# A change to a kernel

A Trainium2 kernel in raw Bass. Each change is traced through the code before it is run; then its result is given, and at the end why.

## The inputs

From the reference program:

~~~python
kernel_name = 'mk_flamingo_gated_d1_seqx_r4_4e9aef'
~~~

The reference program's inputs, by name, type and shape:

~~~text
x: float32 [8, 256, 256]
ctx_1024: float32 [8, 256, 256]
g_xattn: float32 [1]
g_ffn: float32 [1]
L0_xattn_Wq: float32 [256, 256]
L0_xattn_bq: float32 [256]
L0_xattn_Wk: float32 [256, 256]
L0_xattn_bk: float32 [256]
L0_xattn_Wv: float32 [256, 256]
L0_xattn_bv: float32 [256]
L0_xattn_Wo: float32 [256, 256]
L0_xattn_bo: float32 [256]
L0_ffn_cn_w1: float32 [256, 256]
L0_ffn_cn_b1: float32 [256]
L0_ffn_cn_w2: float32 [256, 128]
L0_ffn_cn_b2: float32 [128]
L0_ffn_cn_w3: float32 [128, 64]
L0_ffn_cn_b3: float32 [64]
L0_ffn_cn_w4: float32 [64, 1]
L0_ffn_cn_b4: float32 [1]
L0_ffn_gc_w1: float32 [256, 128]
L0_ffn_gc_b1: float32 [128]
L0_ffn_gc_w2: float32 [128, 64]
L0_ffn_gc_b2: float32 [64]
L0_ffn_gc_w3: float32 [64, 1]
L0_ffn_gc_b3: float32 [1]
L0_ffn_adaptive_range: float32 [1]
~~~

## The kernel

This version passes the check below. Parts that the changes do not touch are left out, as marked.

~~~python
import concourse.bass as bass
from concourse import mybir
from contextlib import ExitStack
FP32 = mybir.dt.float32
F32R = mybir.dt.float32r
ALU = mybir.AluOpType
ACT = mybir.ActivationFunctionType
AX = mybir.AxisListType
P = 128
B, S, D = 8, 256, 256
H = 16
DK = D // H
C = D // P
TC = S // P
HC = H // C
G = H // 4
SLOT = 32
# ... lines 18 to 23 stand in the diff
MAX_STORED = 16 * C
CYCLES = 3
# ... lines 26 to 28 left out
N2 = 2 * S
# ... lines 30 to 33 left out
class At:
    def __init__(self, base):
        self.base, self.u, self.ring = base, base % 2, base % RING
    def n(self):
        return self.base
    def back(self, n):
        return At(self.base - n)
    def count(self, per, more):
        return per * self.base + more
    def count_of_parity(self, per):
        return per * (self.base // 2 + 1)
    def count_stacked(self, o):
        uses = self.base // RING
        return STACKED * (uses + 1) + (16 * uses if o == 0 else 0)
class Step:
    def __init__(self, base):
        self.base = base
    def batch(self, stage):
        lag = STAGES.index(stage)
        if not 0 <= self.base - lag < B:
            return None
        return At(self.base - lag)
# ... lines 56 to 58 left out
def build(nc, x, ctx_in, g_xattn, g_ffn, wq, bq, wk, bk, wv, bv, wo, bo,
          w1, b1, w2, b2, w3, b3, w4, b4, gw1, gb1, gw2, gb2, gw3, gb3, arange, out):
    with ExitStack() as stack:
        def sb(name, shape, dt=FP32):
            return stack.enter_context(nc.sbuf_tensor(name, shape, dt))
        def sem(name):
            return stack.enter_context(nc.semaphore(name))
# ... lines 66 to 69 left out
        k_st = [place(f"k_st{u}", 2 * u + 1, [P, HC, S], F32R) for u in range(RING)]
# ... lines 71 to 74 left out
        ident = sb("ident", [P, P])
        ones = sb("ones", [P, P])
# ... lines 77 to 79 left out
        wkv_hi, wkv_lo = (sb(f"wkv_{part}", [P, 2, C, D], F32R) for part in ("hi", "lo"))
        wqo = sb("wqo", [P, 2, C, D])
# ... lines 82 to 91 left out
        bqk = sb("bqk", [P, 2, C])
        bv_col = sb("bv_col", [P, C])
# ... lines 94 to 107 left out
        x_t = sb("x_t", [P, C, S])
# ... lines 109 to 112 left out
        ct_hi, ct_lo = (sb(f"ct_{part}", [P, 2, C, S], F32R) for part in ("hi", "lo"))
        q_hi = sb("q_hi", [P, 2, C, S], F32R)
        q_lo = sb("q_lo", [P, 2, C, S], F32R)
        k_hi = sb("k_hi", [P, 2, C, S], F32R)
        k_lo = sb("k_lo", [P, 2, C, S], F32R)
# ... lines 118 to 123 left out
        o_n = sb("o_n", [P, TC, D])
        x_b = sb("x_b", [P, TC, D])
        x2n = sb("x2n", [P, TC, D])
# ... lines 127 to 130 left out
        x2 = sb("x2", [P, B, TC, D])
# ... lines 132 to 160 left out
        bank = [stack.enter_context(nc.psum_tensor(f"bank{i}", [P, 512], FP32)) for i in range(8)]
        st_bank, s1_bank, pv_bank, misc = bank[0:2], bank[2:4], bank[4], bank[5:8]
# ... lines 163 to 173 left out
        sem_of = {n: sem(n) for n in names}
        x_loaded = [sem(f"x_loaded{n}") for n in range(B)]
        c_loaded = [sem(f"c_loaded{u}") for u in range(2)]
        stacked = [[sem(f"stacked{u}{o}") for o in range(C)] for u in range(RING)]
        max_stored = [sem(f"max_stored{half}") for half in range(2)]
        weight_in = [sem(f"weight_in{i}") for i in range(4)]
        k_ones = [sem(f"k_ones{u}") for u in range(RING)]
# ... lines 181 to 186 stand in the diff
         prep_done, gates_ready, w4_zeroed, ones_done, v_zeroed, v_ones, aggr_done, rstd_added, rstd_done, xn_done,
         c_tp_ready, ct_hi_done, x_tp_ready, x_t_copied,
         k_ready, k_hi_done, k_lo_done, q_ready, q_hi_done, q_lo_done, v_ready, v_done,
# ... lines 190 to 193 left out
         x_hi_done, x_parts_done, uv_ready, uv_done, mixed_done, xr_done, tw_done, gl_ready, gl_done, base_done,
          signs_done, w_lo_done, ct_lo_done, bv_repeated, wo_bv_ready, wo_bv_added, out_scaled, coefficients_done, w1_split) = [sem_of[n] for n in names]
# ... lines 196 to 201 left out
        def bank_of(use):
            return next(m for m in range(3) if any(u[0] == use for u in USES[m]))
        def free_bank(pe, st, use):
            m = bank_of(use)
            order = USES[m]
            i = [u[0] for u in order].index(use)
            for back in range(1, 3 * len(order)):
                name, stage, signal, per, more = order[(i - back) % len(order)]
                at = Step(st.base + (i - back) // len(order)).batch(stage)
                if at is not None:
                    pe.wait_ge(signal, at.count(per, more))
                    break
# ... lines 214 to 219 stand in the diff
            return misc[2] if n < TP else uv_bank[n % 2]
        weight_bank = [pv_bank, misc[0], pv_bank, misc[0]]
        def weight_columns(part, w):
            return part[:, w // 2, :, :].rearrange("p c n -> p (c n)")
# ... lines 224 to 230 left out
        def _(sp):
            def load(at):
                sp.dma_start(x_in[:, at.n(), :, :],
                             x[at.n(), :, :].rearrange("(t p) d -> p t d", p=P)).then_inc(x_loaded[at.base], 16)
                if at.base >= 2:
                    sp.wait_ge(c_tp_ready, at.back(2).count(1, 1))
                sp.dma_start(c_in[:, at.u, :, :],
                             ctx_in[at.n(), :, :].rearrange("(t p) d -> p t d", p=P)).then_inc(c_loaded[at.u], 16)
            def stack_part(at, stack, i, part, o):
                sp.dma_start(stack[at.ring][i:P:PARTS, o * HC // 2:(o + 1) * HC // 2, :].bitcast(FP32),
                             part[:, at.u, o, :].bitcast(FP32)).then_inc(stacked[at.ring][o], 16)
            def stack_queries(at, blocks):
                if 0 in blocks:
                    if at.base < RING:
                        sp.wait_ge(q_zeroed[at.ring], 1)
                    else:
# ... lines 247 to 268 stand in the diff
                sp.wait_ge(max_t_copied, at.count(2, half + 1))
                for i in range(2):
                    sp.dma_start(q_st[at.ring][MAX_ROWS[i]:P:GROUP_ROWS, half * (HC // 2):(half + 1) * (HC // 2), :].bitcast(FP32),
                                 max_t[half][i * HC * TC:(i + 1) * HC * TC, :].bitcast(FP32)).then_inc(max_stored[half], 16)
            load(At(0))
            for i, bias in enumerate((bq, bk)):
                for c in range(C):
                    sp.dma_start(bqk[:, i, c:c + 1], bias.rearrange("(o h c r a) -> o c r h a", o=C, c=C, r=DK, a=1)[c],
                                 allow_slow_non_contiguous=True).then_inc(bias_in, 16)
            for c in range(C):
                sp.dma_start(bv_col[:, c:c + 1], bv[c * P:(c + 1) * P].rearrange("(p a) -> p a", a=1),
                             allow_slow_non_contiguous=True).then_inc(bias_in, 16)
            load(At(1))
            for w, i in ((wv, 2), (wo, 3)):
                sp.dma_start(w_raw[:, i, :, :], w.rearrange("(c p) i -> p c i", p=P)).then_inc(weight_in[i], 16)
            def load_params():
                sp.dma_start(w1_sb[:, :, :], w1.rearrange("(c p) i -> p c i", p=P)).then_inc(params_in, 16)
                sp.dma_start(w2_sb[:, :, :], w2.rearrange("(c p) i -> p c i", p=P)).then_inc(params_in, 16)
                sp.dma_start(w3_sb[:, :], w3).then_inc(params_in, 16)
                sp.dma_start(gw1_sb[:, :, :], gw1.rearrange("(c p) i -> p c i", p=P)).then_inc(params_in, 16)
                sp.dma_start(gw2_sb[:, :], gw2).then_inc(params_in, 16)
# ... lines 290 to 293 left out
            def step(st):
# ... lines 295 to 298 left out
                if st.base == 1:
                    stack_queries(At(1), (0,))
                    stack_keys(At(1), (0,))
                    store_max(b, 0)
# ... lines 303 to 305 left out
                if a:
                    if a.base + 2 < B:
# ... lines 308 to 326 stand in the diff
            pool.wait_ge(ident_done, 1)
            nc.gpsimd.affine_select(out=ident[:, :], in_=ident[:, :], compare_op=ALU.not_equal, fill=1.0,
# ... lines 329 to 331 left out
            pool.wait_ge(half_neg_done, 2)
            nc.gpsimd.memset(q_st[0][:, :, :].bitcast(FP32), 0.0).then_inc(q_zeroed[0], 1)
# ... lines 334 to 346 stand in the diff
                nc.gpsimd.memset(w4_col[:, :], 0.0).then_inc(w4_zeroed, 1)
                pool.wait_ge(w4_zeroed, 1)
# ... lines 349 to 366 left out
            def scale_of(mean_var, aggr_done, sums, dst, at, added, done):
# ... lines 368 to 370 left out
                nc.gpsimd.tensor_tensor(dst, sums[:, :], half_neg[:, :], ALU.pow).then_inc(done, 1)
# ... lines 372 to 382 left out
            def residual(d):
# ... lines 384 to 386 left out
                for t in range(TC):
                    nc.gpsimd.tensor_tensor(x_b[:, t, :], x_in[:, d.n(), t, :], bo_bc[:, :], ALU.add).then_inc(xb_done, 1)
# ... lines 389 to 399 left out
            def unfold(b):
# ... lines 401 to 406 left out
                for to, of, factor in ((0, 2, 1.0), (1, 3, -1.0), (2, 0, -1.0), (3, 1, 1.0)):
                    last = nc.gpsimd.tensor_scalar(tw[:, b, :, to * Q:(to + 1) * Q], xr[:, b, :, of * Q:(of + 1) * Q],
                                                   factor, None, ALU.mult)
                last.then_inc(tw_done, 1)
            def step(st):
                a, d = st.batch("A"), st.batch("D")
                if d:
                    residual(d)
# ... lines 415 to 420 stand in the diff
                    normalize_input(n)
                if d:
# ... lines 423 to 435 stand in the diff
            unfold(1)
            output_scale(last)
# ... lines 438 to 443 left out
            nc.gpsimd.tensor_scalar(tw[:, b, t, :], tw[:, b, t, :], factor(b, 2, t), None, ALU.mult).then_inc(part_scaled, 1)
            pool.wait_ge(part_scaled, 2)
            nc.gpsimd.tensor_tensor(x2[:, b, t, :], x2[:, b, t, :], tw[:, b, t, :], ALU.add).then_inc(finished[b][t], 1)
        @block.tensor
        def _(pe):
            pe.wait_ge(ident_done, 2)
# ... lines 450 to 458 stand in the diff
                                                   w_raw[:, w, co, ci * P:(ci + 1) * P], ident[:, :])
                last.then_inc(w_tp_ready, 1)
            def transposes(psum, src, ready):
# ... lines 462 to 465 left out
                last.then_inc(ready, 1)
            def product(psum, pairs):
                for i, (lhs_t, rhs) in enumerate(pairs):
                    last = nc.tensor.matmul(psum, lhs_t, rhs, start=(i == 0), stop=(i == len(pairs) - 1))
                return last
            def times_kv(src, w):
                return [(s_part[:, ci, :], w_part[:, w, ci, :]) for s_part, w_part in
# ... lines 473 to 482 stand in the diff
                for t in range(TC):
                    last = product(psum[:, t * D:(t + 1) * D], [(src[:, t * P:(t + 1) * P], w) for src, w in pairs])
                last.then_inc(ready, 1)
            def max_product(b, j, i, t):
                psum = max_psum(b, j, i)
# ... lines 488 to 491 left out
            def exp_product(c, j, e, i):
                g, t = j // 2, j % 2
                rows = slice(e * GROUP_ROWS, (e + 1) * GROUP_ROWS)
                return nc.tensor.matmul(st_bank[e][:, i * S:(i + 1) * S],
                                        k_st[c.ring][rows, 2 * g + i, t * P:(t + 1) * P], q_st[c.ring][rows, 2 * g + i, :],
                                        start=True, stop=True)
            def max_bank_free(b, j, n):
                if b.base > 0:
# ... lines 500 to 505 stand in the diff
                else:
                    pe.wait_ge(s1_maxed, 16)
            def scores(b, c, j):
                if b and j % 4 == 0:
                    pe.wait_ge(stacked[b.ring][j // 4], b.count_stacked(j // 4))
# ... lines 511 to 549 left out
            def transpose_max(st, at, half, use):
                pe.wait_ge(max_parts_done, at.count(2, half + 1))
                psum = free_bank(pe, st, use)
                if use == "max0" and at.base == B - 1:
                    pe.wait_ge(v_done, B - 1)
                    psum = max_bank(at, use)
# ... lines 556 to 558 left out
            def transpose_outputs(st, d, half):
                pe.wait_ge(o_t_copied, d.count(2, half + 1))
                psum = free_bank(pe, st, "o_a" if half == 0 else "o_b")
# ... lines 562 to 586 left out
            def layer1(n):
                p = n % PAIRS
                if n < PAIRS:
                    pe.wait_ge(uv_done, TP * (p + 1))
                    src = lambda k: uv[p][k]
                else:
                    pe.wait_ge(mixed_done, n - PAIRS + 1)
                    src = lambda k: mixed[:, p, k, :]
# ... lines 595 to 619 left out
            def layer4(n):
# ... lines 621 to 626 left out
                    last = nc.tensor.matmul(l4_bank[:, 2 * t:2 * t + 2], h3[n % 2][:, t * P:(t + 1) * P], w4_col[:, :],
                                            start=True, stop=True)
# ... lines 629 to 635 stand in the diff
                pe.wait_ge(c_loaded[a.u], a.count_of_parity(16))
                transposes(free_bank(pe, st, "c_t"), c_in[:, a.u, :, :], c_tp_ready)
# ... lines 638 to 652 stand in the diff
                psum = free_bank(pe, st, "v") if t == 0 else misc[bank_of("v")]
                project_row(psum, times_kv((ct_hi[:, b.u, :, :], ct_lo[:, b.u, :, :]), 1), v_ready, t)
            def transpose_normed(st, d):
                pe.wait_ge(o_normed, d.count(2, 2))
                transposes(free_bank(pe, st, "o_nt"), o_n, o_nt_ready)
# ... lines 658 to 665 left out
            def step(st):
                a, b, c, d, e = (st.batch(x) for x in STAGES)
                a = a if st.base >= 2 else None
                for j in range(8):
# ... lines 670 to 672 left out
                    if j in (2, 4, 6) and c:
# ... lines 674 to 680 stand in the diff
                            if d.base == 0:
                                pe.wait_ge(wo_bv_added, 1)
# ... lines 683 to 689 stand in the diff
                            transpose_outputs(st, d, 1)
                        if st.base == LAST:
                            transpose_state(st, e)
                    if j == 2 and a:
                        project_q(st, a)
                    if j == 3:
                        if d:
                            transpose_normed(st, d)
                        if a:
                            project_k(st, a)
# ... lines 700 to 702 left out
                    if j == 5 and d:
# ... lines 704 to 710 stand in the diff
                        products(0, j - 2)
# ... lines 712 to 717 left out
            for _ in range(WARM):
                nc.tensor.transpose(misc[1][:, 0:P], ident[:, :], ident[:, :])
            transpose_weight(0, weight_bank[0])
# ... lines 721 to 735 stand in the diff
            transpose_outputs(tail, last, 0)
# ... lines 737 to 784 left out
        def _(act):
# ... lines 786 to 788 left out
            def copy_weight(i, psum):
                w = W_ORDER[i]
                act.wait_ge(w_tp_ready, i + 1)
                nc.scalar.copy(weight_columns(wkv_hi if w in (1, 2) else wqo, w), psum[:, :]).then_inc(w_t_copied, 1)
            def split_hi(p):
                act.wait_ge(state_ready, 2 * (2 * p + 2))
                if p < 2:
                    for last in (B - 3, B - 2, B - 1):
                        for o in range(C):
                            act.wait_ge(stacked[last % RING][o], At(last).count_stacked(o))
                else:
                    act.wait_ge(uv_ready, TP * (p - 1))
                for ci in range(C):
                    nc.scalar.copy(x_hi[p % 2][ci], state[:, 2 * p:2 * p + 2, ci, :]).then_inc(x_hi_done, 1)
# ... lines 803 to 814 stand in the diff
                    act.wait_ge(l1_ready, 2 * n + co + 1)
                    if co == 0 and n >= 2:
                        act.wait_ge(l2_ready, n - 1)
                    nc.scalar.activation(h1[n % 2][:, co, :], l1_bank[co][:, :], ACT.Gelu,
                                         bias=b1_sb[:, co:co + 1]).then_inc(g1_done, 1)
            def gelu2(n):
# ... lines 821 to 823 left out
                nc.scalar.activation(h2[n % 2], l2_bank[:, :], ACT.Gelu, bias=b2_sb[:, :]).then_inc(g2_done, 1)
            def gelu3(n):
# ... lines 826 to 828 left out
                nc.scalar.activation(h3[n % 2], l3_bank[:, 0:S], ACT.Gelu, bias=b3_sb[:, :]).then_inc(g3_done, 1)
# ... lines 830 to 834 left out
            def tanh_z(n):
                act.wait_ge(l4_ready, n + 1)
                nc.scalar.activation(tz[:, n, :, :].rearrange("p h t -> p t h"),
                                     l4_bank[:, 0:2 * TC].rearrange("p (t h) -> p t h", h=2), ACT.Tanh,
                                     bias=half_b[:, 0:1], scale=0.5).then_inc(tanh_z_done, 1)
            def copy_context(a):
                act.wait_ge(c_tp_ready, a.count(1, 1))
                nc.scalar.copy(ct_hi[:, a.u, :, :].rearrange("p c s -> p (c s)"), misc[bank_of("c_t")][:, :]).then_inc(ct_hi_done, 1)
# ... lines 843 to 858 stand in the diff
                    act.wait_ge(max_stored[half], at.count(MAX_STORED, 0))
                nc.scalar.copy(max_t[half][:, :], max_bank(at, use)[0:2 * HC * TC, 0:P]).then_inc(max_t_copied, 1)
# ... lines 861 to 863 left out
            def copy_normed(d):
                act.wait_ge(o_nt_ready, d.count(1, 1))
                nc.scalar.copy(o_nt[:, :, :].rearrange("p c s -> p (c s)"), misc[bank_of("o_nt")][:, :]).then_inc(o_nt_copied, 1)
            def copy_values(b):
                act.wait_ge(v_ready, b.count(2, 2))
                if b.base == 0:
                    act.wait_ge(v_ones, 1)
                nc.scalar.copy(v_sl[:, b.u, :, :, 0:DK], misc[bank_of("v")][:, :].rearrange("p (t h e) -> p t h e", t=TC, e=DK)
                               ).then_inc(v_done, 1)
            def copy_state(e, psum):
                act.wait_ge(x2_tp_ready, e.count(1, 1))
                for ci in range(C):
                    nc.scalar.activation(state[:, e.n(), ci, :], psum[:, ci * S:(ci + 1) * S], ACT.Identity,
                                         accum_out=sums[:, ci, e.n():e.n() + 1]).then_inc(state_ready, 1)
            def step(st):
                a, b, c, d, e = (st.batch(x) for x in STAGES)
                a = a if st.base >= 2 else None
                for j in range(8):
                    if c:
                        for i in range(2):
# ... lines 884 to 887 left out
                            nc.scalar.activation(probs[:, j % 4, 2 * e_row:2 * e_row + 2, :].rearrange("p i s -> p (i s)"),
# ... lines 889 to 895 stand in the diff
                            copy_context(a)
# ... lines 897 to 902 stand in the diff
                            copy_state(e, misc[bank_of("x2_t")])
                    if j == 2 and a:
                        split_q(a)
                    if j == 3:
                        if d:
                            copy_normed(d)
                        if a:
                            split_k(a)
                    if j == 4:
                        if c:
# ... lines 913 to 922 stand in the diff
                            split_hi(0)
# ... lines 924 to 934 left out
                if st.base == 2:
# ... lines 936 to 953 stand in the diff
            act.wait_ge(prep_done, 1)
            gelu1(0)
            copy_state(At(B - 2), misc[bank_of("x2_t")])
# ... lines 957 to 971 left out
            nc.scalar.activation(gh1[:, :], gl_bank[:, 0:B], ACT.Gelu, bias=gb1_sb[:, :], scale=1.0 / S).then_inc(gl_done, 1)
            copy_uv(3, 0)
            act.wait_ge(gl_ready, 2)
            nc.scalar.activation(gh2[:, :], gl_bank[0:64, 64:64 + B], ACT.Gelu, bias=gb2_sb[:, :]).then_inc(gl_done, 1)
            copy_uv(3, 1)
            act.wait_ge(gl_ready, 3)
            nc.scalar.activation(gz[:, :], gl_bank[:, 128:128 + B], ACT.Tanh, bias=half_b[:, 1:2], scale=0.5).then_inc(gl_done, 1)
# ... lines 979 to 996 left out
            scale_residual(2)
# ... lines 998 to 1003 stand in the diff
            nc.vector.memset(k_st[0][:, :, :].bitcast(FP32), 1.0).then_inc(k_ones[0], 1)
            def low_part(dst, psum, hi, hi_done, count, done):
                dve.wait_ge(hi_done, count)
# ... lines 1007 to 1018 stand in the diff
                nc.vector.tensor_tensor(bo_bc[:, :], bo_bc[:, :], misc[0][:, 0:D], ALU.add).then_inc(wo_bv_added, 1)
                dve.wait_ge(tanh_done, 1)
                dve.wait_ge(wo_bv_added, 1)
                nc.vector.tensor_scalar(bo_bc[:, :], bo_bc[:, :], tanh_g[:, 0:1], None, ALU.mult).then_inc(gates_ready, 1)
# ... lines 1023 to 1027 left out
            def prepare_ffn():
# ... lines 1029 to 1032 left out
                nc.vector.tensor_scalar(gain[:, 1:2], scal[:, 2:3], 0.7, None, ALU.mult).then_inc(prep_done, 1)
            def split_w1(j):
# ... lines 1035 to 1037 left out
                moved, ci = divmod(j % 4, C)
# ... lines 1039 to 1041 left out
                if j < 4:
                    nc.vector.tensor_scalar(uv_hi[:, ci, cols], w1_rows, factor, None, ALU.mult).then_inc(w1_split, 1)
# ... lines 1044 to 1054 left out
            def split_max(at, half):
# ... lines 1056 to 1058 left out
                hi, lo = (max_parts[:, half, i, :, :, :].rearrange("p c h t -> p c (h t)") for i in range(2))
# ... lines 1060 to 1062 left out
                nc.vector.tensor_tensor(lo, nm, hi.bitcast(FP32), ALU.subtract).then_inc(max_parts_done, 1)
            def input_statistics(n):
                dve.wait_ge(x_loaded[n.base], 16)
                for t in range(TC):
                    nc.vector.bn_stats(stats[:, t, :], x_in[:, n.n(), t, :])
                if n.base >= 1:
                    dve.wait_ge(xn_done, n.count(1, 0))
                dve.drain()
                for t in range(TC):
                    nc.vector.bn_aggr(mean_var[:, t, :], stats[:, t, :]).then_inc(aggr_done, 1)
            def residual_sum(d):
                dve.wait_ge(y_ready, d.count(1, 1))
                dve.wait_ge(xb_done, d.count(2, 2))
                nc.vector.scalar_tensor_tensor(x2[:, d.n(), :, :].rearrange("p t d -> p (t d)"),
                                               misc[0][:, :], tanh_g[:, 0:1], x_b[:, :, :].rearrange("p t d -> p (t d)"),
                                               ALU.mult, ALU.add).then_inc(x2_done, 1)
                dve.wait_ge(x2_done, d.count(1, 1))
                nc.vector.bn_stats(stats2[:, 0, :], x2[:, d.n(), 0, :])
            def output_statistics(d):
                nc.vector.bn_stats(stats2[:, 1, :], x2[:, d.n(), 1, :])
# ... lines 1083 to 1092 stand in the diff
                src = misc[bank_of("o_a")][:, :].rearrange("p (t h e) -> p t h e", t=TC, e=SLOT)
                rd = rden[:, :, :, :].rearrange("p t g i -> p t (g i)")
                nc.vector.reciprocal(rd, src[:, :, :, DK]).then_inc(rden_done, 1)
# ... lines 1096 to 1098 left out
                nc.vector.tensor_tensor(o_n[:, :, half * P:(half + 1) * P].rearrange("p t (h e) -> p t h e", e=DK),
                                        src[:, :, :, 0:DK], rd.unsqueeze(3).to_broadcast([P, TC, HC, DK]),
                                        ALU.mult).then_inc(o_normed, 1)
            def split_lo(p):
                for ci in range(C):
                    dve.wait_ge(x_hi_done, 2 * p + ci + 1)
                    nc.vector.tensor_tensor(x_lo[p % 2][ci], state[:, 2 * p:2 * p + 2, ci, :],
                                            x_hi[p % 2][ci].bitcast(FP32), ALU.subtract).then_inc(x_parts_done, 1)
            def split_context(a):
                low_part(flat(ct_lo[:, a.u, :, :]), misc[bank_of("c_t")][:, :], flat(ct_hi[:, a.u, :, :]), ct_hi_done, a.count(1, 1), ct_lo_done)
            def normalize_input(a):
                dve.wait_ge(rstd_done, a.count(1, 1))
                if a.base >= 1:
                    dve.wait_ge(x_tp_ready, a.count(1, 0))
                for t in range(TC):
# ... lines 1114 to 1123 stand in the diff
                for j in range(8):
                    if j == 0 and c:
                        split_max(c, 1)
                    if j == 4 and b:
                        split_max(b, 0)
                    if b:
# ... lines 1130 to 1142 stand in the diff
                        if d:
                            norm_outputs(d, 1)
                        if 1 < st.base and st.base + 1 < B:
                            input_statistics(At(st.base + 1))
# ... lines 1147 to 1165 left out
                    prepare_gates()
                if st.base == 3:
# ... lines 1168 to 1181 stand in the diff
            norm_outputs(last, 1)
            residual_sum(last)
# ... lines 1184 to 1192 left out
            nc.vector.tensor_scalar(base_c[:, :], gz[:, :], gain[:, 1:2], 0.1, ALU.mult, ALU.add).then_inc(base_done, 1)
# ... lines 1194 to 1200 left out
            def finish_tiles(tiles):
                for b, t in tiles:
                    if (b, t) in SCALED_BY_ACT:
                        dve.wait_ge(out_scaled, SCALED_BY_ACT.index((b, t)) + 1)
                    nc.vector.scalar_tensor_tensor(x2[:, b, t, :], tw[:, b, t, :], factor(b, 2, t),
                                                   x2[:, b, t, :], ALU.mult, ALU.add).then_inc(finished[b][t], 1)
            def finish(p):
                if p == 0:
                    dve.wait_ge(tw_done, B)
                    scale_tiles(((0, 0), (0, 1), (1, 0), (1, 1)))
                    finish_tiles(((0, 0), (0, 1), (1, 0), (1, 1)))
                if p == 1:
                    scale_tiles(((3, 0), (3, 1)))
# ... lines 1214 to 1223 stand in the diff
            def turn_v(p):
                for k in range(TP):
                    nc.vector.scalar_tensor_tensor(v_of(p, k), u_of(p, k), column(minus_c1[:, p, :, :], k), v_of(p, k),
                                                   ALU.mult, ALU.add)
# ... lines 1228 to 1285 left out
~~~

## The check

Each version is built for the chip and then run in the instruction-level simulator with its race detector on. The run must end, and the outputs must be finite and agree with the reference within bounds. A version can fail by a data race, a semaphore race, a deadlock, NaN or inf, wrong values, a read of memory that it has not written, or a refusal by the build. The simulator fills memory that was never written with NaN and refuses most reads of bytes that still belong to an earlier tile.

## Change 1, to the kernel above

~~~diff
--- before.py
+++ after.py
@@ -18,6 +18,7 @@
 GROUP_ROWS = 64
 PARTS = 4
 WARM = 18
+FILL = 5
 MAX_ROWS = (GROUP_ROWS - 5, GROUP_ROWS - 1)
 RING = 3
 STACKED = 16 * 6
@@ -181,6 +182,8 @@
         q_zeroed = [sem(f"q_zeroed{u}") for u in range(RING)]
         zeros_done = sem("zeros_done")
         stored = sem("stored")
+        wq_copied = sem("wq_copied")
+        full_done = [sem(f"full_done{i}") for i in range(2)]
         finished = [[sem(f"finished{b}{t}") for t in range(TC)] for b in range(B)]
         part_scaled = sem("part_scaled")
         (ident_done, half_neg_done, params_in, gates_in, small_in, bias_in, w_tp_ready, w_t_copied, tanh_done,
@@ -214,6 +217,8 @@
             return misc[m]
         def max_bank(at, use):
             return misc[1] if use == "max0" and at.base == B - 1 else misc[bank_of(use)]
+        def projected(at, use, c):
+            return st_bank["qk".index(use)] if at.base == 0 and c == 1 else misc[bank_of(use)]
         def max_psum(b, j, i):
             return st_bank[i] if b.base == 0 and j % 2 else s1_bank[i]
         def uv_psum(n):
@@ -247,22 +252,22 @@
                         sp.wait_ge(st_ready, at.back(RING).count(16, 16))
                         sp.wait_ge(zeros_done, 1)
                         sp.dma_start(q_st[at.ring][MAX_ROWS[0]:P:GROUP_ROWS, :, :].bitcast(FP32), zeros[:, :, :]).then_inc(stacked[at.ring][0], 16)
-                sp.wait_ge(q_hi_done, at.count(2, 2))
+                sp.wait_ge(q_hi_done, at.count(2, 1 + blocks[-1]))
                 for o in blocks:
                     stack_part(at, q_st, 0, q_hi, o)
                     stack_part(at, q_st, 2, q_hi, o)
-                sp.wait_ge(q_lo_done, at.count(2, 2))
+                sp.wait_ge(q_lo_done, at.count(2, 1 + blocks[-1]))
                 for o in blocks:
                     stack_part(at, q_st, 1, q_lo, o)
             def stack_keys(at, blocks):
                 if at.base < RING:
                     sp.wait_ge(k_ones[at.ring], 1)
-                if at.base > 0:
-                    sp.wait_ge(k_hi_done, at.count(2, 2))
-                    for o in blocks:
+                sp.wait_ge(k_hi_done, at.count(2, 1 + blocks[-1]))
+                for o in blocks:
+                    if at.base > 0 or o > 0:
                         stack_part(at, k_st, 0, k_hi, o)
                         stack_part(at, k_st, 1, k_hi, o)
-                sp.wait_ge(k_lo_done, at.count(2, 2))
+                sp.wait_ge(k_lo_done, at.count(2, 1 + blocks[-1]))
                 for o in blocks:
                     stack_part(at, k_st, 2, k_lo, o)
             def store_max(at, half):
@@ -308,19 +313,19 @@
                         load(At(a.base + 2))
                     stack_queries(a, range(C))
                     stack_keys(a, range(C))
+                if b and st.base > 1:
+                    store_max(b, 0)
                 if st.base == 2:
                     load_params()
-                if b and st.base > 1:
-                    store_max(b, 0)
             run_steps(step)
-            for b in (0, 1, 3, 2, 5):
+            for b in (0, 1, 3, 2):
                 for t in range(TC):
                     sp.wait_ge(finished[b][t], 1)
                 sp.dma_start(out[b, :, :].rearrange("(t p) d -> p t d", p=P), x2[:, b, :, :]).then_inc(stored, 16)
-            for b, t in ((7, 1), (4, 0), (4, 1), (6, 0), (6, 1), (7, 0)):
+            for b, t in ((5, 0), (4, 0), (7, 1), (6, 1), (5, 1)):
                 sp.wait_ge(finished[b][t], 1)
                 sp.dma_start(out[b, t * P:(t + 1) * P, :], x2[:, b, t, :]).then_inc(stored, 16)
-            sp.wait_ge(stored, 16 * 11)
+            sp.wait_ge(stored, 16 * 12)
         @block.gpsimd
         def _(pool):
             nc.gpsimd.memset(ident[:, :], 0.0).then_inc(ident_done, 1)
@@ -334,13 +339,21 @@
             def load_small(pairs, done):
                 for dst, src in pairs:
                     pool.dma_start(dst, src, allow_slow_non_contiguous=True).then_inc(done, 16)
-            def zero_rest():
+            def fill_second():
                 nc.gpsimd.memset(q_st[1][:, :, :].bitcast(FP32), 0.0).then_inc(q_zeroed[1], 1)
                 nc.gpsimd.memset(k_st[1][:, :, :].bitcast(FP32), 1.0).then_inc(k_ones[1], 1)
                 nc.gpsimd.memset(v_sl[:, :, :, :, DK:SLOT].rearrange("p u t h e -> p (u t h) e"), 0.0).then_inc(v_zeroed, 1)
                 pool.wait_ge(v_zeroed, 1)
                 nc.gpsimd.memset(v_sl[:, :, :, :, DK:DK + 1].rearrange("p u t h e -> p (u t h) e"), 1.0).then_inc(v_ones, 1)
-                pool.wait_ge(v_ones, 1)
+                pool.wait_ge(bias_in, 16 * 6)
+                pool.wait_ge(ones_done, 1)
+                for ci in range(C):
+                    nc.gpsimd.tensor_scalar(x2n[:, ci, 0:P], ones[:, :], bv_col[:, ci:ci + 1], None, ALU.mult).then_inc(bv_repeated, 1)
+            def low_second(i, full, hi, lo, done):
+                for c in range(C):
+                    pool.wait_ge(full_done[i], c + 1)
+                    nc.gpsimd.tensor_tensor(lo[:, 1, c, :], full[:, c, :], hi[:, 1, c, :].bitcast(FP32), ALU.subtract).then_inc(done, 1)
+            def fill_third():
                 nc.gpsimd.memset(q_st[2][:, :, :].bitcast(FP32), 0.0).then_inc(q_zeroed[2], 1)
                 nc.gpsimd.memset(k_st[2][:, :, :].bitcast(FP32), 1.0).then_inc(k_ones[2], 1)
                 nc.gpsimd.memset(zeros[:, :, :], 0.0).then_inc(zeros_done, 1)
@@ -415,6 +428,9 @@
                 if st.base == LAST:
                     pool.wait_ge(st_ready, 16 * (B - 1))
                     unfold(0)
+                if st.base == 1:
+                    low_second(0, o_n, q_hi, q_lo, q_lo_done)
+                    low_second(1, x_b, k_hi, k_lo, k_lo_done)
                 if st.base + 1 < B:
                     n = At(st.base + 1)
                     input_scale(n)
@@ -423,13 +439,14 @@
                     output_scale(d)
                     normalize_output(d)
                 if st.base == 1:
+                    fill_third()
                     load_gates()
                 if st.base == 2:
                     load_ffn()
             input_scale(At(0))
             input_scale(At(1))
             normalize_input(At(1))
-            zero_rest()
+            fill_second()
             run_steps(step)
             last = At(B - 1)
             residual(last)
@@ -450,9 +467,11 @@
             def transpose_weight(i, psum):
                 w = W_ORDER[i]
                 pe.wait_ge(weight_in[w], 16 * C if w < 2 else 16)
-                if i >= 2:
-                    pe.wait_ge(w_t_copied, 2)
+                if i == 2:
+                    pe.wait_ge(w_t_copied, 1)
                     pe.wait_ge(w_lo_done, 1)
+                if i == 3:
+                    pe.wait_ge(wq_copied, 1)
                 for ci in range(C):
                     for co in range(C):
                         last = nc.tensor.transpose(psum[:, ci * D + co * P:ci * D + (co + 1) * P],
@@ -473,10 +492,9 @@
                         ((src[0], wkv_hi), (src[0], wkv_lo), (src[1], wkv_hi)) for ci in range(C)]
             def times_qo(src, w):
                 return [(src[:, ci, :], wqo[:, w, ci, :]) for ci in range(C)]
-            def project(psum, pairs, ready):
-                for co in range(C):
-                    last = product(psum[:, co * S:(co + 1) * S], [(w[:, co * P:(co + 1) * P], src) for src, w in pairs])
-                last.then_inc(ready, 1)
+            def project(psum, pairs, ready, blocks):
+                for co in blocks:
+                    product(psum[:, co * S:(co + 1) * S], [(w[:, co * P:(co + 1) * P], src) for src, w in pairs]).then_inc(ready, 1)
             def project_row(psum, pairs, ready, t):
                 product(psum[:, t * D:(t + 1) * D], [(src[:, t * P:(t + 1) * P], w) for src, w in pairs]).then_inc(ready, 1)
             def project_rows(psum, pairs, ready):
@@ -500,6 +518,9 @@
                     pe.wait_ge(s1_maxed, b.count(16, 2 * j + n - 1))
                 elif j >= 2:
                     pe.wait_ge(s1_maxed, 2 * j + n - 3)
+                elif j == 1:
+                    pe.wait_ge(q_lo_done, 2)
+                    pe.wait_ge(k_lo_done, 2)
             def exp_bank_free(c, j, n):
                 if c.base > 0 or 2 * j + n >= 2:
                     pe.wait_ge(exp_done, c.count(16, 2 * j + n - 1))
@@ -629,7 +650,7 @@
                 last.then_inc(l4_ready, 1)
             def output_bias():
                 pe.wait_ge(bv_repeated, C)
-                pe.wait_ge(w_t_copied, 4)
+                pe.wait_ge(w_t_copied, 3)
                 product(misc[0][:, 0:D], [(x2n[:, ci, 0:P], wqo[:, 1, ci, :]) for ci in range(C)]
                         ).then_inc(wo_bv_ready, 1)
             def transpose_context(st, a):
@@ -638,15 +659,17 @@
             def transpose_x(st, a):
                 pe.wait_ge(xn_done, a.count(1, 1))
                 transposes(free_bank(pe, st, "x_t"), xn, x_tp_ready)
-            def project_k(st, a):
+            def project_k(st, a, blocks=range(C)):
                 pe.wait_ge(ct_lo_done, a.count(1, 1))
-                project(free_bank(pe, st, "k"), times_kv((ct_hi[:, a.u, :, :], ct_lo[:, a.u, :, :]), 0), k_ready)
-            def project_q(st, a):
+                psum = free_bank(pe, st, "k") if blocks[0] == 0 else projected(a, "k", 1)
+                project(psum, times_kv((ct_hi[:, a.u, :, :], ct_lo[:, a.u, :, :]), 0), k_ready, blocks)
+            def project_q(st, a, blocks=range(C)):
                 pe.wait_ge(x_t_copied, a.count(1, 1))
-                project(free_bank(pe, st, "q"), times_qo(x_t, 0), q_ready)
+                psum = free_bank(pe, st, "q") if blocks[0] == 0 else projected(a, "q", 1)
+                project(psum, times_qo(x_t, 0), q_ready, blocks)
             def project_v(st, b, t):
                 if b.base == 0:
-                    pe.wait_ge(w_t_copied, 4)
+                    pe.wait_ge(w_t_copied, 2)
                     pe.wait_ge(w_lo_done, 2)
                 if b.base == B - 1:
                     pe.wait_ge(max_t_copied, b.count(2, 1))
@@ -674,7 +697,7 @@
                         times_value_pair(c, j - 2)
                     if j == 0:
                         if st.base == 1:
-                            project_k(st, At(1))
+                            project_q(st, At(1))
                         if a:
                             transpose_context(st, a)
                         if d:
@@ -683,7 +706,14 @@
                             transpose_outputs(st, d, 0)
                         if c:
                             transpose_max(st, c, 1, "max1")
+                    if st.base == 1:
+                        if j == 0:
+                            pe.wait_ge(w_t_copied, 3)
+                        for _ in range(FILL):
+                            nc.tensor.transpose(misc[0][:, 0:P], ident[:, :], ident[:, :])
                     if j == 1:
+                        if st.base == 1:
+                            project_k(st, At(1))
                         if a:
                             transpose_x(st, a)
                         if d:
@@ -704,7 +734,11 @@
                         project_y(st, d)
                     if j == 6 and e and st.base < LAST:
                         transpose_state(st, e)
-                    if j == 7 and b:
+                    if j == 5 and st.base == 1:
+                        project_v(st, b, 0)
+                    if j == 6 and st.base == 1:
+                        project_v(st, b, 1)
+                    if j == 7 and b and st.base > 1:
                         project_v(st, b, 0)
                         project_v(st, b, 1)
                     if st.base == B and 2 <= j < 2 + TP:
@@ -721,15 +755,16 @@
             transpose_weight(1, weight_bank[1])
             transpose_context(Step(0), At(0))
             transpose_x(Step(0), At(0))
-            pe.wait_ge(w_t_copied, 2)
-            project_q(Step(0), At(0))
+            pe.wait_ge(wq_copied, 1)
+            pe.wait_ge(w_t_copied, 1)
             pe.wait_ge(w_lo_done, 1)
-            project_k(Step(0), At(0))
+            for o in range(C):
+                project_q(Step(0), At(0), (o,))
+                project_k(Step(0), At(0), (o,))
+            transpose_weight(2, weight_bank[2])
+            transpose_context(Step(1), At(1))
             transpose_x(Step(1), At(1))
-            transpose_weight(2, weight_bank[2])
             transpose_weight(3, weight_bank[3])
-            transpose_context(Step(1), At(1))
-            project_q(Step(1), At(1))
             run_steps(step)
             tail, last = Step(TAIL), At(B - 1)
             times_value_pair(last, 6)
@@ -803,12 +838,12 @@
             def copy_uv(p, k):
                 act.wait_ge(uv_ready, TP * p + k + 1)
                 nc.scalar.copy(uv[p][k], uv_psum(TP * p + k)[:, :]).then_inc(uv_done, 1)
-            def project_hi(at, i, dst, ready, done, psum):
+            def project_hi(at, i, dst, ready, done, use, blocks):
                 if at.base == 0 and i == 0:
                     act.wait_ge(bias_in, 16 * 6)
-                act.wait_ge(ready, at.count(1, 1))
-                for c in range(C):
-                    nc.scalar.activation(dst[:, at.u, c, :], psum[:, c * S:(c + 1) * S], ACT.Identity,
+                for c in blocks:
+                    act.wait_ge(ready, at.count(2, blocks[-1] + 1))
+                    nc.scalar.activation(dst[:, at.u, c, :], projected(at, use, c)[:, c * S:(c + 1) * S], ACT.Identity,
                                          bias=bqk[:, i, c:c + 1]).then_inc(done, 1)
             def gelu1(n):
                 for co in range(C):
@@ -843,16 +878,20 @@
             def copy_x_t(a):
                 act.wait_ge(x_tp_ready, a.count(1, 1))
                 nc.scalar.copy(x_t[:, :, :].rearrange("p c s -> p (c s)"), misc[bank_of("x_t")][:, :]).then_inc(x_t_copied, 1)
-            def split_q(a):
-                project_hi(a, 0, q_hi, q_ready, q_hi_done, misc[bank_of("q")])
-            def stack_first_keys(o):
+            def split_q(a, blocks=range(C)):
+                project_hi(a, 0, q_hi, q_ready, q_hi_done, "q", blocks)
+            def stack_first_keys():
                 act.wait_ge(k_ones[0], 1)
-                act.wait_ge(k_hi_done, 2)
+                act.wait_ge(k_hi_done, 1)
                 for i in range(2):
-                    act.dma_start(k_st[0][i:P:PARTS, o * HC // 2:(o + 1) * HC // 2, :].bitcast(FP32),
-                                  k_hi[:, 0, o, :].bitcast(FP32)).then_inc(stacked[0][o], 16)
-            def split_k(a):
-                project_hi(a, 1, k_hi, k_ready, k_hi_done, misc[bank_of("k")])
+                    act.dma_start(k_st[0][i:P:PARTS, 0:HC // 2, :].bitcast(FP32),
+                                  k_hi[:, 0, 0, :].bitcast(FP32)).then_inc(stacked[0][0], 16)
+            def copy_full(i, dst, psum):
+                for c in range(C):
+                    nc.scalar.activation(dst[:, c, :], psum[:, c * S:(c + 1) * S], ACT.Identity,
+                                         bias=bqk[:, i, c:c + 1]).then_inc(full_done[i], 1)
+            def split_k(a, blocks=range(C)):
+                project_hi(a, 1, k_hi, k_ready, k_hi_done, "k", blocks)
             def copy_max(at, half, use):
                 act.wait_ge(max_tp_ready, at.count(2, half + 1))
                 if at.base >= 1:
@@ -889,7 +928,8 @@
                                                  st_bank[e_row][:, :], ACT.Exp, scale=DK ** -0.5).then_inc(exp_done, 1)
                     if j == 0:
                         if st.base == 1:
-                            split_k(At(1))
+                            split_q(At(1))
+                            copy_full(0, o_n, misc[bank_of("q")])
                         if d:
                             copy_outputs(d, 1)
                         if a:
@@ -897,6 +937,9 @@
                         if c:
                             copy_max(c, 1, "max1")
                     if j == 1:
+                        if st.base == 1:
+                            split_k(At(1))
+                            copy_full(1, x_b, misc[bank_of("k")])
                         if a:
                             copy_x_t(a)
                         if st.base == LAST:
@@ -913,10 +956,12 @@
                             copy_outputs(c, 0)
                         if b:
                             copy_max(b, 0, "max0")
+                    if j == 6 and st.base == 1:
+                        copy_values(b)
                     if j == 7:
                         if e and st.base < LAST:
                             copy_state(e, misc[bank_of("x2_t")])
-                        if b:
+                        if b and st.base > 1:
                             copy_values(b)
                     if st.base == B:
                         if j == 1:
@@ -936,18 +981,17 @@
                     act.wait_ge(gates_in, 16 * 6)
                     nc.scalar.activation(tanh_g[:, :], scal[:, 0:2], ACT.Tanh).then_inc(tanh_done, 1)
             copy_weight(0, weight_bank[0])
-            copy_weight(1, weight_bank[1])
             copy_context(At(0))
             copy_x_t(At(0))
-            split_q(At(0))
-            split_k(At(0))
-            stack_first_keys(0)
+            split_q(At(0), (0,))
+            split_k(At(0), (0,))
+            stack_first_keys()
+            split_q(At(0), (1,))
+            split_k(At(0), (1,))
+            copy_weight(2, weight_bank[2])
+            copy_context(At(1))
             copy_x_t(At(1))
-            copy_context(At(1))
-            stack_first_keys(1)
-            copy_weight(2, weight_bank[2])
             copy_weight(3, weight_bank[3])
-            split_q(At(1))
             run_steps(step)
             last = At(B - 1)
             copy_outputs(last, 1)
@@ -998,6 +1042,9 @@
             tanh_z(UNITS - 1)
             for i in range(3, len(SCALED_BY_ACT)):
                 scale_residual(i)
+            for b, t in ((6, 0), (7, 0), (4, 1)):
+                act.wait_ge(finished[b][t], 1)
+                act.dma_start(out[b, t * P:(t + 1) * P, :], x2[:, b, t, :]).then_inc(stored, 16)
         @block.vector
         def _(dve):
             nc.vector.memset(ones[:, :], 1.0).then_inc(ones_done, 1)
@@ -1007,12 +1054,11 @@
                 nc.vector.tensor_tensor(dst, psum, hi.bitcast(FP32), ALU.subtract).then_inc(done, 1)
             def weight_lo(i):
                 w = W_ORDER[i]
-                low_part(weight_columns(wkv_lo, w), weight_bank[i][:, :], weight_columns(wkv_hi, w), w_t_copied, i + 1, w_lo_done)
+                low_part(weight_columns(wkv_lo, w), weight_bank[i][:, :], weight_columns(wkv_hi, w), w_t_copied, i // 2 + 1, w_lo_done)
             flat = lambda x: x.rearrange("p c s -> p (c s)")
-            def prepare_values():
-                dve.wait_ge(bias_in, 16 * 6)
-                for ci in range(C):
-                    nc.vector.tensor_scalar(x2n[:, ci, 0:P], ones[:, :], bv_col[:, ci:ci + 1], None, ALU.mult).then_inc(bv_repeated, 1)
+            def copy_query_weight():
+                dve.wait_ge(w_tp_ready, 2)
+                nc.vector.tensor_copy(weight_columns(wqo, 0), weight_bank[1][:, :]).then_inc(wq_copied, 1)
             def prepare_gates():
                 dve.wait_ge(wo_bv_ready, 1)
                 dve.wait_ge(gates_in, 16 * 6)
@@ -1083,10 +1129,10 @@
                 dve.drain()
                 for t in range(TC):
                     nc.vector.bn_aggr(mean_var_all[:, d.n(), t, :], stats2[:, t, :]).then_inc(aggr2_done, 1)
-            def project_lo(at, i, hi, lo, hi_done, done, psum):
-                dve.wait_ge(hi_done, at.count(2, 2))
-                for c in range(C):
-                    nc.vector.scalar_tensor_tensor(lo[:, at.u, c, :], psum[:, c * S:(c + 1) * S], bqk[:, i, c:c + 1],
+            def project_lo(at, i, hi, lo, hi_done, done, use, blocks):
+                for c in blocks:
+                    dve.wait_ge(hi_done, at.count(2, blocks[-1] + 1))
+                    nc.vector.scalar_tensor_tensor(lo[:, at.u, c, :], projected(at, use, c)[:, c * S:(c + 1) * S], bqk[:, i, c:c + 1],
                                                    hi[:, at.u, c, :].bitcast(FP32), ALU.add, ALU.subtract).then_inc(done, 1)
             def norm_outputs(d, half):
                 dve.wait_ge(o_tp_ready, d.count(2, half + 1))
@@ -1114,10 +1160,10 @@
                     last = nc.vector.tensor_scalar(xn[:, t, :], x_in[:, a.n(), t, :], mean_var[:, t, 0:1], rstd[:, t:t + 1],
                                                    ALU.subtract, ALU.mult)
                 last.then_inc(xn_done, 1)
-            def low_q(a):
-                project_lo(a, 0, q_hi, q_lo, q_hi_done, q_lo_done, misc[bank_of("q")])
-            def low_k(a):
-                project_lo(a, 1, k_hi, k_lo, k_hi_done, k_lo_done, misc[bank_of("k")])
+            def low_q(a, blocks=range(C)):
+                project_lo(a, 0, q_hi, q_lo, q_hi_done, q_lo_done, "q", blocks)
+            def low_k(a, blocks=range(C)):
+                project_lo(a, 1, k_hi, k_lo, k_hi_done, k_lo_done, "k", blocks)
             def step(st):
                 a, b, c, d, e = (st.batch(x) for x in STAGES)
                 a = a if st.base >= 2 else None
@@ -1130,13 +1176,8 @@
                         max_of(b, j)
                     if j == 0 and d:
                         norm_outputs(d, 0)
-                    if st.base == 1:
-                        if j == 0:
-                            low_q(At(1))
-                        if j == 1:
-                            low_k(At(1))
-                        if j == 2:
-                            weight_lo(2)
+                    if st.base == 1 and j == 2:
+                        input_statistics(At(2))
                     if j == 1 and a:
                         split_context(a)
                     if j == 2:
@@ -1168,14 +1209,15 @@
                     prepare_ffn()
             input_statistics(At(0))
             normalize_input(At(0))
+            weight_lo(0)
+            copy_query_weight()
+            split_context(At(0))
             input_statistics(At(1))
-            weight_lo(0)
-            split_context(At(0))
-            low_q(At(0))
-            low_k(At(0))
+            for o in range(C):
+                low_q(At(0), (o,))
+                low_k(At(0), (o,))
+            weight_lo(2)
             split_context(At(1))
-            prepare_values()
-            input_statistics(At(2))
             run_steps(step)
             last = At(B - 1)
             norm_outputs(last, 0)
@@ -1214,10 +1256,10 @@
                     finish_tiles(((3, 0), (3, 1), (2, 0), (2, 1)))
                 if p == 2:
                     scale_tiles(((5, 0), (5, 1)))
-                    finish_tiles(((5, 0), (5, 1)))
+                    finish_tiles(((5, 0),))
                 if p == 3:
                     scale_tiles(((7, 1),))
-                    finish_tiles(((7, 1), (4, 1), (6, 0), (6, 1), (7, 0)))
+                    finish_tiles(((7, 1), (6, 0), (6, 1), (7, 0), (5, 1), (4, 1)))
             u_of = lambda p, k: uv[p][k][:, 0:D]
             v_of = lambda p, k: uv[p][k][:, D:2 * D]
             column = lambda x, k: x[:, k // TC, k % TC:k % TC + 1]
~~~

### Trace

1. The hunks in order.
   - Constants: `FILL`.
   - Semaphores: `wq_copied`, `full_done[2]`. New `projected`: batch 0, block 1 uses `st_bank[0]` (q) or `st_bank[1]` (k).
   - SP: stacking waits `1 + blocks[-1]`; SP stacks batch 0's `k_hi` block 1. `store_max` comes before `load_params`. Output stores are redistributed, `stored` ends at 16*12.
   - Pool: `zero_rest` becomes `fill_second` (now with `bv_repeated`) and `fill_third`; `low_second` writes `q_lo`/`k_lo` of batch 1 from `o_n`, `x_b`.
   - PE: weight waits, `project` increments per block, a new `j == 1` bank wait, later `project_q`/`project_k` of batch 1, filler transposes into `misc[0]`, `project_v` at j 5 and 6 of step 1, new prologue.
   - ACT: per-block splits, `copy_full`, prologue order, three output DMAs.
   - DVE: `copy_query_weight`, prologue order, `input_statistics(At(2))` at j 2, finishing order.

2. Weight counts. ACT now runs `copy_weight(0)`, `(2)`, `(3)`, so `w_t_copied` reaches 1, 2, 3. `weight_lo(0)` waits 0//2+1 = 1 and `weight_lo(2)` waits 2: both match. Transpose 2 reuses `pv_bank` after `w_t_copied` 1 and `w_lo_done` 1, so both readers are finished. Transpose 3 reuses `misc[0]` after `wq_copied` 1, its only reader being the DVE copy. `output_bias` waits 3, covering wo. `project_v` waits 2 and `w_lo_done` 2, covering wv high and low. `wqo[:, 0]` is written by DVE before `pe.wait_ge(wq_copied, 1)` opens.

3. Batch 0 blocks. `project_q` block 0 makes `q_ready` 1, then k block 0, q block 1 in `st_bank[0]`, k block 1 in `st_bank[1]`. ACT waits `at.count(2, blocks[-1] + 1)`: 1, then 2. DVE waits `q_hi_done` 1, then 2. Does PE write block 1 into a bank being read? Block 0 lives in misc and block 1 in `st_bank`, so the banks differ. For batch 2 the block range waits for 6, after both halves, which keeps PE out of the one bank.

4. Who next writes `st_bank`? `max_psum` picks it for batch 0 at odd j. At j 1 the new branch waits `q_lo_done` 2 and `k_lo_done` 2; each DVE low increment follows the ACT high read. At j 3 `s1_maxed` waits cover it. Closed by the two new waits.

5. Stacking. For batch 0, ACT puts two k parts on `stacked[0][0]`, SP the third plus three q parts: 6*16 = 96 = `STACKED`. Block 1: SP puts q three and k three, the condition `at.base > 0 or o > 0` being true: 96. For batch 1, block 0 the wait is `count(2, 1)` = 3, which needs batch 1's first high part. For a full range it is the old value 2 per batch.

6. Batch 1 lows. ACT runs `split_q(At(1))`, then `copy_full(0, o_n, misc[bank_of("q")])`, later the k pair into `x_b`. Pool waits `full_done[i]` at c+1 and reads both full and high. Is the high part covered? Its activations precede the full ones on ACT, whose queue the Trainium skill calls strict FIFO, and the engine-attached increment of the later one fires on completion. Operands are all SBUF, [128, 256] each, legal for Pool. A bank release that goes by `q_lo_done` 4 follows Pool's read of full, which follows ACT's last PSUM read.

7. Do two engines' increments of `q_lo_done` mix? DVE gives 2 for batch 0. Pool's two need `full_done`, hence `q_ready` of batch 1, and PE has by then passed scores of batch 0 only at j 0. Is the ordering already there? The prologue's `transpose_context(Step(1), At(1))` and `transpose_x(Step(1), At(1))` use `free_bank`, which waits on the preceding bank use; its table is left out. For k, PE's j 1 wait on both lows precedes `project_k(At(1))`. For q, the path rests on the q bank itself having to be released before its next write. Batch 2's DVE increments require the reused q and k banks, again released after batch 1's lows. No printed line opens a crossing.

8. Scratch. `o_n` is written by `norm_outputs` and `x_b` by `residual`, in later steps. Those outputs depend on later scores, thus on `stacked` for batch 1. For batch 0's normed outputs in step 3, step 2's scores of batch 1 have already waited on `stacked`, fed after Pool's lows. `x2n` is written by Pool after `bias_in` 96 and `ones_done`; `output_bias` waits `bv_repeated` 2. Closed.

9. Filler into `misc[0]`. At j 0 `pe.wait_ge(w_t_copied, 3)` clears ACT's read of transposed wo. Could another reader be in `misc[0]` during step 1? `USES` is left out. The printed code bounds it: weight 1 sits in `misc[0]` while c_t and x_t are transposed, and old weight 3 entered it without waiting on any q or k low, so those uses lie in banks 1 and 2. The final `max0` is diverted to `misc[1]` with a `v_done` wait, which places v there; the diversion coincides with uv products in `misc[2]`, pointing to max0 in bank 2. y is in `misc[0]`, with stage D absent in step 1. The call of `output_bias` is on an unseen line; a call inside the j loop would matter, but `prepare_gates` reading it follows DVE's later steps. No conflict is shown.

10. v moved. In step 1, ACT copies max0 at j 4 and PE's matching block lies before j 5. `copy_values` at j 6 waits `v_ready` 2, produced at PE j 6; `v_ones` comes from `fill_second`. PE needs Pool's k lows at most, and Pool reaches them first in step 1. No cycle.

11. Statistics. DVE's `input_statistics(At(2))` waits `xn_done` 2 from Pool's prologue; Pool's `input_scale(At(2))` comes after. The load of x[2] is on an unseen SP line, but the former version needed it still earlier. `fill_third` precedes batch 2's stacking waits on `q_zeroed[2]` and `k_ones[2]`.

12. Outputs. SP stores four whole batches and five tiles, ACT three tiles: 12 DMAs, and the eight tiles of 4 to 7 appear once each. DVE still finishes (5,1) and (4,1), after ACT's last `scale_residual`, so ACT's final waits are not circular.

13. The riskiest new access is the unguarded filler write to `misc[0]`, closed for the weight by `pe.wait_ge(w_t_copied, 3)` and for other uses by the bank placement inferred in step 9. Second is the shared `q_lo_done`. Both hold on the printed lines, so the forecast is a pass, with residual doubt on the hidden bank table.

Verdict before the run: it passes the check (chance of passing: 80 in 100).

### Result

The version passed the check. It also gave the right result on a Trainium2 chip.

## Why change 1 passed

A near version failed with a data race:

~~~text
PsumBankConflict: PSUM bank conflict (core 0): Activation READ(bank7) and the earlier PE WRITE(bank7) both use PSUM bank 7, partitions 0-31, and nothing orders them: the earlier instruction is PE instruction #44 and engine Activation is only synchronized with PE instructions through #36.
Prior Instruction I-658 :  PE Matmult out=[dt.float32@bank7_set+256:[[512, 128], [1, 256]]] in=[dt.float32@x_t_set+256:[[512, 128], [1, 256]], dt.float32@wqo_set+384:[[1024, 128], [1, 128]]] start_tensor_calc=False stop_tensor_calc=True tile_size=(128, 128) tile_position=(0, 0)  update:S[q_ready]++1
[cut]
~~~

From that version to this one:

~~~diff
--- before.py
+++ after.py
@@ -218,4 +218,6 @@
         def max_bank(at, use):
             return misc[1] if use == "max0" and at.base == B - 1 else misc[bank_of(use)]
+        def projected(at, use, c):
+            return st_bank["qk".index(use)] if at.base == 0 and c == 1 else misc[bank_of(use)]
         def max_psum(b, j, i):
             return st_bank[i] if b.base == 0 and j % 2 else s1_bank[i]
@@ -517,4 +519,7 @@
                 elif j >= 2:
                     pe.wait_ge(s1_maxed, 2 * j + n - 3)
+                elif j == 1:
+                    pe.wait_ge(q_lo_done, 2)
+                    pe.wait_ge(k_lo_done, 2)
             def exp_bank_free(c, j, n):
                 if c.base > 0 or 2 * j + n >= 2:
@@ -657,9 +662,9 @@
             def project_k(st, a, blocks=range(C)):
                 pe.wait_ge(ct_lo_done, a.count(1, 1))
-                psum = free_bank(pe, st, "k") if blocks[0] == 0 else misc[bank_of("k")]
+                psum = free_bank(pe, st, "k") if blocks[0] == 0 else projected(a, "k", 1)
                 project(psum, times_kv((ct_hi[:, a.u, :, :], ct_lo[:, a.u, :, :]), 0), k_ready, blocks)
             def project_q(st, a, blocks=range(C)):
                 pe.wait_ge(x_t_copied, a.count(1, 1))
-                psum = free_bank(pe, st, "q") if blocks[0] == 0 else misc[bank_of("q")]
+                psum = free_bank(pe, st, "q") if blocks[0] == 0 else projected(a, "q", 1)
                 project(psum, times_qo(x_t, 0), q_ready, blocks)
             def project_v(st, b, t):
@@ -834,10 +839,10 @@
                 act.wait_ge(uv_ready, TP * p + k + 1)
                 nc.scalar.copy(uv[p][k], uv_psum(TP * p + k)[:, :]).then_inc(uv_done, 1)
-            def project_hi(at, i, dst, ready, done, psum, blocks):
+            def project_hi(at, i, dst, ready, done, use, blocks):
                 if at.base == 0 and i == 0:
                     act.wait_ge(bias_in, 16 * 6)
                 for c in blocks:
-                    act.wait_ge(ready, at.count(2, c + 1))
-                    nc.scalar.activation(dst[:, at.u, c, :], psum[:, c * S:(c + 1) * S], ACT.Identity,
+                    act.wait_ge(ready, at.count(2, blocks[-1] + 1))
+                    nc.scalar.activation(dst[:, at.u, c, :], projected(at, use, c)[:, c * S:(c + 1) * S], ACT.Identity,
                                          bias=bqk[:, i, c:c + 1]).then_inc(done, 1)
             def gelu1(n):
@@ -875,5 +880,5 @@
                 nc.scalar.copy(x_t[:, :, :].rearrange("p c s -> p (c s)"), misc[bank_of("x_t")][:, :]).then_inc(x_t_copied, 1)
             def split_q(a, blocks=range(C)):
-                project_hi(a, 0, q_hi, q_ready, q_hi_done, misc[bank_of("q")], blocks)
+                project_hi(a, 0, q_hi, q_ready, q_hi_done, "q", blocks)
             def stack_first_keys():
                 act.wait_ge(k_ones[0], 1)
@@ -887,5 +892,5 @@
                                          bias=bqk[:, i, c:c + 1]).then_inc(full_done[i], 1)
             def split_k(a, blocks=range(C)):
-                project_hi(a, 1, k_hi, k_ready, k_hi_done, misc[bank_of("k")], blocks)
+                project_hi(a, 1, k_hi, k_ready, k_hi_done, "k", blocks)
             def copy_max(at, half, use):
                 act.wait_ge(max_tp_ready, at.count(2, half + 1))
@@ -1125,8 +1130,8 @@
                 for t in range(TC):
                     nc.vector.bn_aggr(mean_var_all[:, d.n(), t, :], stats2[:, t, :]).then_inc(aggr2_done, 1)
-            def project_lo(at, i, hi, lo, hi_done, done, psum, blocks):
+            def project_lo(at, i, hi, lo, hi_done, done, use, blocks):
                 for c in blocks:
-                    dve.wait_ge(hi_done, at.count(2, c + 1))
-                    nc.vector.scalar_tensor_tensor(lo[:, at.u, c, :], psum[:, c * S:(c + 1) * S], bqk[:, i, c:c + 1],
+                    dve.wait_ge(hi_done, at.count(2, blocks[-1] + 1))
+                    nc.vector.scalar_tensor_tensor(lo[:, at.u, c, :], projected(at, use, c)[:, c * S:(c + 1) * S], bqk[:, i, c:c + 1],
                                                    hi[:, at.u, c, :].bitcast(FP32), ALU.add, ALU.subtract).then_inc(done, 1)
             def norm_outputs(d, half):
@@ -1157,7 +1162,7 @@
                 last.then_inc(xn_done, 1)
             def low_q(a, blocks=range(C)):
-                project_lo(a, 0, q_hi, q_lo, q_hi_done, q_lo_done, misc[bank_of("q")], blocks)
+                project_lo(a, 0, q_hi, q_lo, q_hi_done, q_lo_done, "q", blocks)
             def low_k(a, blocks=range(C)):
-                project_lo(a, 1, k_hi, k_lo, k_hi_done, k_lo_done, misc[bank_of("k")], blocks)
+                project_lo(a, 1, k_hi, k_lo, k_hi_done, k_lo_done, "k", blocks)
             def step(st):
                 a, b, c, d, e = (st.batch(x) for x in STAGES)
~~~

Splitting batch 0's projection by block is the likeliest place to break. PE projects q block 1 while ScalarE may still read q block 0. In the near version both blocks used `misc[bank_of("q")]`. The reported PE write is `bank7_set+256` with `update:S[q_ready]++1`, input `x_t_set+256` and weight `wqo_set+384` (ci 1, co 1), so it is q block 1. Since `misc` is `bank[5:8]`, bank 7 is `misc[2]`. The Activation read is `split_q` on block 0: Activation was synchronized with PE only through #36, the write is #44, and the eight PE matmuls after #36 are the six of k block 0 and the two of q block 1, so #36 is the last matmul of q block 0. The columns are disjoint, but the rule, from the message and the PSUM skill page, goes by bank and partitions (quadrant), not by address.

The passing version sends batch 0's block 1 through `projected` to `st_bank[0]` (q) or `st_bank[1]` (k), for writer and both readers. In the other calls both blocks share one bank, and `act.wait_ge(ready, at.count(2, blocks[-1] + 1))` holds the first read until both blocks are written: 4 for batch 1, where the near version's `c + 1` opened at 3. The borrowed banks are next used for batch 0's scores at j 1, where `pe.wait_ge(q_lo_done, 2)` and `pe.wait_ge(k_lo_done, 2)` make PE wait for the last DVE readers.

The trace in hindsight. The forecast was right. Step 3 decided it: "Block 0 lives in misc and block 1 in `st_bank`, so the banks differ", with the count 6 for batch 2 correct; step 4 closed the borrowed banks. No printed count in the steps proves wrong. Step 13 ranks the filler into `misc[0]` as riskiest, though the near failure lay in step 3's place. Step 9 rested on the left-out `USES` table; its inference from the old weight 3 is weak, because the old PE order ran `transpose_x(Step(1), At(1))`, with its `free_bank` wait, first. The message puts q in bank 7, `misc[2]`, which agrees with it. Steps 7 and 10 also leaned on left-out waits, and step 12's "after ACT's last `scale_residual`" on the left-out `SCALED_BY_ACT`. The clean run settles the filler and `q_lo_done` doubts for the simulator; the chip run shows a right result.

To carry over. When a PSUM projection is split so that a reader starts on one block while PE writes the next, check that the blocks lie in different banks or that the reader waits for the last block, and check the next writer of any borrowed bank against its last reader.
